# Rescheduling the side jobs of an attention pipeline: new order and slots for the first head pair's projections, and small slot moves in the steady-state lists

A Trainium2 kernel in raw Bass, reviewed for correctness before it was run.

## The reference

~~~python
import numpy as np
import jax
import jax.numpy as jnp
def _softmax(x, axis=-1):
    return jax.nn.softmax(x, axis=axis)
def _gelu(x):
    return jax.nn.gelu(x, approximate=True)
def _silu(x):
    return jax.nn.silu(x)
def _sigmoid(x):
    return jax.nn.sigmoid(x)
def _layernorm(x, axis=-1, eps=1e-05):
    m = jnp.mean(x, axis=axis, keepdims=True)
    v = jnp.var(x, axis=axis, keepdims=True)
    return (x - m) / jnp.sqrt(v + eps)
def _scatter_add(tgt, idx, src, axis=0):
    return tgt.at[idx].add(src)
def _segment_sum(src, seg, n):
    return jax.ops.segment_sum(src, seg, n)
kernel_name = 'mk_macaron_d1_jaxref_r8_7b8f40'
def setup_inputs(seed: int=0):
    np.random.seed(seed)
    _w = jnp.asarray
    def _L0_attn_setup():
        import jax, jax.numpy as jnp
        import numpy as np
        B, N, D = (2, 256, 128)
        H, DH = (16, 64)
        SOFTCLAMP = 50.0
        SCALE = DH ** (-0.5)
        key = jax.random.key(seed)
        ks = jax.random.split(key, 5)
        std = D ** (-0.5)
        return {'x': jax.random.normal(ks[0], (B, N, D), dtype=jnp.float32), 'Wq': jax.random.normal(ks[1], (H * DH, D), dtype=jnp.float32) * std, 'Wk': jax.random.normal(ks[2], (H * DH, D), dtype=jnp.float32) * std, 'Wv': jax.random.normal(ks[3], (H * DH, D), dtype=jnp.float32) * std, 'Wo': jax.random.normal(ks[4], (D, H * DH), dtype=jnp.float32) * std}
    _L0_attn_in = _L0_attn_setup()
    def _L0_ffn_setup():
        import jax, jax.numpy as jnp
        import numpy as np
        EPS = 1e-08
        def _ternary_linear(x, w):
            alpha = jnp.mean(jnp.abs(w))
            w_t = jnp.sign(w) * (jnp.abs(w) > 0.5 * alpha).astype(w.dtype)
            w_q = w + jax.lax.stop_gradient(w_t - w)
            d = x.shape[-1]
            rms = jnp.sqrt(jnp.sum(x * x, axis=-1, keepdims=True)) / jnp.sqrt(jnp.asarray(d, x.dtype))
            x_norm = x / (rms + EPS)
            return jnp.einsum('bsd,fd->bsf', x_norm, w_q)
        key = jax.random.key(seed)
        k1, k2, k3 = jax.random.split(key, 3)
        d_model, d_ff = (128, 512)
        B, S = (4, 512)
        x = jax.random.normal(k1, (B, S, d_model), dtype=jnp.float32)
        w_up = jax.random.normal(k2, (d_ff, d_model), dtype=jnp.float32) * 0.02
        w_down = jax.random.normal(k3, (d_model, d_ff), dtype=jnp.float32) * 0.02
        return {'x': x, 'w_up': w_up, 'w_down': w_down}
    _L0_ffn_in = _L0_ffn_setup()
    _d = {'L0_attn_x': _L0_attn_in['x'], 'L0_attn_Wq': _L0_attn_in['Wq'], 'L0_attn_Wk': _L0_attn_in['Wk'], 'L0_attn_Wv': _L0_attn_in['Wv'], 'L0_attn_Wo': _L0_attn_in['Wo'], 'L0_ffn_w_up': _L0_ffn_in['w_up'], 'L0_ffn_w_down': _L0_ffn_in['w_down']}
    _x0 = _d['L0_attn_x']
    _d['L0_attn_x'] = jax.random.normal(jax.random.fold_in(jax.random.key(seed), 1), (1, 2048, 128), dtype=_x0.dtype)
    del _x0
    return _d
def reference(L0_attn_x, L0_attn_Wq, L0_attn_Wk, L0_attn_Wv, L0_attn_Wo, L0_ffn_w_up, L0_ffn_w_down):
    def _L0_attn_ref(x, Wq, Wk, Wv, Wo):
        import jax, jax.numpy as jnp
        import numpy as np
        B, N, D = (2, 256, 128)
        H, DH = (16, 64)
        SOFTCLAMP = 50.0
        SCALE = DH ** (-0.5)
        b, n, _ = x.shape
        q = jnp.einsum('bnd,fd->bnf', x, Wq).reshape(b, n, H, DH).transpose(0, 2, 1, 3)
        k = jnp.einsum('bnd,fd->bnf', x, Wk).reshape(b, n, H, DH).transpose(0, 2, 1, 3)
        v = jnp.einsum('bnd,fd->bnf', x, Wv).reshape(b, n, H, DH).transpose(0, 2, 1, 3)
        sim = jnp.einsum('bhid,bhjd->bhij', q, k) * SCALE
        sim = SOFTCLAMP * jnp.tanh(sim / SOFTCLAMP)
        causal = jnp.tril(jnp.ones((n, n), dtype=bool))
        sim = jnp.where(causal, sim, jnp.finfo(sim.dtype).min)
        attn = jax.nn.softmax(sim, axis=-1)
        out = jnp.einsum('bhij,bhjd->bhid', attn, v)
        out = out.transpose(0, 2, 1, 3).reshape(b, n, H * DH)
        return jnp.einsum('bnf,df->bnd', out, Wo)
    def _L0_ffn_ref(x, w_up, w_down):
        import jax, jax.numpy as jnp
        import numpy as np
        EPS = 1e-08
        def _ternary_linear(x, w):
            alpha = jnp.mean(jnp.abs(w))
            w_t = jnp.sign(w) * (jnp.abs(w) > 0.5 * alpha).astype(w.dtype)
            w_q = w + jax.lax.stop_gradient(w_t - w)
            d = x.shape[-1]
            rms = jnp.sqrt(jnp.sum(x * x, axis=-1, keepdims=True)) / jnp.sqrt(jnp.asarray(d, x.dtype))
            x_norm = x / (rms + EPS)
            return jnp.einsum('bsd,fd->bsf', x_norm, w_q)
        h = jax.nn.gelu(_ternary_linear(x, w_up), approximate=False)
        return _ternary_linear(h, w_down)
    x = L0_attn_x
    x = x + 0.5 * _L0_ffn_ref(_layernorm(x, axis=-1), L0_ffn_w_up, L0_ffn_w_down)
    x = x + _L0_attn_ref(_layernorm(x, axis=-1), L0_attn_Wq, L0_attn_Wk, L0_attn_Wv, L0_attn_Wo)
    x = x + 0.5 * _L0_ffn_ref(_layernorm(x, axis=-1), L0_ffn_w_up, L0_ffn_w_down)
    return x
_drawn_inputs = setup_inputs
def setup_inputs(seed=0):
    import zlib
    import numpy as np
    out = dict(_drawn_inputs(seed))
    spreads = {}
    factors = {}
    for name, (base, spread) in spreads.items():
        noise = np.random.default_rng([zlib.crc32(name.encode()), seed]).standard_normal(out[name].shape)
        drawn = base * np.exp(spread * noise) if base else spread * noise
        out[name] = jnp.asarray(drawn.astype(out[name].dtype))
    for name, factor in factors.items():
        out[name] = (out[name] * factor).astype(out[name].dtype)
    return out
~~~

## The kernel before

This version passed the check below.

~~~python
from contextlib import ExitStack
import concourse.bass as bass
from concourse import mybir
ALU = mybir.AluOpType
ACT = mybir.ActivationFunctionType
F32 = mybir.dt.float32
F32R = mybir.dt.float32r
P = 128
CH = 512
TPC = CH // P
LEAD = 4
AHEAD = 2
PBUF = 5
ROT = 14
def causal_units(chunks):
    units = []
    for c in reversed(range(chunks)):
        units += [(c, TPC * c + k, P * k) for k in range(TPC)]
        units += [(c, jt, 0) for jt in reversed(range(TPC * c))]
    return units
def bass_macaron_block(nc: bass.Bass, x, wq, wk, wv, wo, w_up, w_down, out):
    _, N, D = x.shape
    F = w_up.shape[0]
    HDH = wq.shape[0]
    DH = 64
    PAIRS = HDH // P
    TILES = N // P
    CHUNKS = N // CH
    FT = F // P
    LN_EPS, RMS_EPS = 1e-5, 1e-8
    SOFTCLAMP = 50.0
    SCALE = DH ** -0.5
    assert D == P and N % CH == 0 and HDH % P == 0 and P == 2 * DH and F % P == 0 and CHUNKS == 4
    UNITS_OF = causal_units(CHUNKS)
    UNITS = len(UNITS_OF)
    first_unit = {c: min(u for u, x_ in enumerate(UNITS_OF) if x_[0] == c) for c in range(CHUNKS)}
    last_unit = {c: max(u for u, x_ in enumerate(UNITS_OF) if x_[0] == c) for c in range(CHUNKS)}
    rank = {c: CHUNKS - 1 - c for c in range(CHUNKS)}
    diag_rank = {}
    for u, (c, jt, _) in enumerate(UNITS_OF):
        if jt >= TPC * c:
            diag_rank[u] = len(diag_rank) + 1
    DIAGS = len(diag_rank)
    POOL_SUMS = (7, 9, 12, 14, 20, 22, 24, 26, 32, 34)
    JOBS = [
        (14, "WT", 0, 1), (15, "WoT", 0, 0), (16, "K", 3, 1), (18, "den", 3, 0), (19, "V", 3, 1), (21, "out", 3, 0),
        (22, "Q", 3, 1), (24, "K", 2, 1), (26, "V", 2, 1), (30, "den", 2, 0), (31, "K", 1, 1), (33, "out", 2, 0),
        (34, "V", 1, 1), (35, "Q", 2, 1), (37, "Q", 1, 1), (38, "den", 1, 0), (40, "K", 0, 1), (42, "den", 0, 0),
        (43, "out", 1, 0), (45, "V", 0, 1), (46, "out", 0, 0), (50, "Q", 0, 1),
    ]
    FIRST_JOBS = [(-1, "xa", 3, 0), (-1, "WT", 0, 0), (-1, "xa", 2, 0), (-1, "K", 3, 0), (-1, "Q", 3, 0),
                  (-1, "V", 3, 0), (-1, "K", 2, 0), (1, "xa", 1, 0), (2, "V", 2, 0), (3, "K", 1, 0), (4, "xa", 0, 0),
                  (6, "V", 1, 0), (7, "K", 0, 0), (9, "Q", 2, 0), (10, "V", 0, 0), (12, "Q", 1, 0), (13, "Q", 0, 0)]
    LAST_JOBS = [(15, "WoT", 0, 0), (18, "den", 3, 0), (21, "out", 3, 0), (24, "fin", 3, 0), (30, "den", 2, 0),
                 (33, "out", 2, 0), (36, "fin", 2, 0), (38, "den", 1, 0), (UNITS, "out", 1, 0), (UNITS, "den", 0, 0),
                 (UNITS, "fin", 1, 0), (UNITS, "out", 0, 0), (UNITS, "fin", 0, 0)]
    ORDER = list(reversed(range(CHUNKS)))
    CHAIN = {"K": 1, "Q": 1, "WT": 1, "den": 3}
    NJ, NFJ = len(JOBS), len(FIRST_JOBS)
    NC = sum(CHAIN.get(j[1], 0) for j in JOBS)
    NFC = sum(CHAIN.get(j[1], 0) for j in FIRST_JOBS)
    assert NJ % 2 == 0 and len(JOBS) == len(LAST_JOBS) + 9 and JOBS == sorted(JOBS, key=lambda j: j[0])
    with ExitStack() as ctx:
        def sb(name, shape, dt=F32):
            return ctx.enter_context(nc.sbuf_tensor(name, shape, dt))
        def sem(name):
            return ctx.enter_context(nc.semaphore(name))
        psum = ctx.enter_context(nc.psum_tensor("psum", [P, 8, CH], F32))
        ident = sb("ident", [P, P])
        ones = sb("ones", [P, P])
        causal = sb("causal", [P, 2, P])
        X = sb("X", [P, TILES, D])
        w_up_nat = sb("w_up_nat", [P, FT, D])
        w_dn_nat = sb("w_dn_nat", [P, F])
        tern_neg = sb("tern_neg", [P, F])
        w_up_t = sb("w_up_t", [P, F], F32R)
        w_dn_t = sb("w_dn_t", [P, FT, D], F32R)
        abs_sum = sb("abs_sum", [P, 2])
        thr = sb("thr", [P, 4])
        stats = sb("stats", [P, TILES, 6])
        mv = sb("mv", [P, TILES, 2])
        root_in = sb("root_in", [P, 2, TILES])
        root_out = sb("root_out", [P, 2, TILES])
        small = sb("small", [P, TILES])
        scale_t = sb("scale_t", [P, TILES])
        shift_t = sb("shift_t", [P, TILES])
        xn = sb("xn", [P, 4, TPC, D])
        xaT = sb("xaT", [P, N])
        yT = sb("yT", [P, N])
        Qs = sb("Qs", [P, 2, N], F32R)
        K1 = sb("K1", [P, 2, N], F32R)
        K2 = sb("K2", [P, 2, N], F32R)
        V = sb("V", [P, TILES, P])
        clamped = sb("clamped", [P, 2, 2, CH])
        probs = sb("probs", [P, PBUF, 2, CH])
        psums = sb("psums", [P, 2, 2, CH])
        den_t = sb("den_t", [P, CH])
        den_r = sb("den_r", [P, CH // 32])
        den_b = sb("den_b", [P, CH])
        rden = sb("rden", [P, CH])
        OT = sb("OT", [P, 2, CH])
        raw_qkv = sb("raw_qkv", [P, 3, D])
        raw_o = sb("raw_o", [P, P])
        WTh = sb("WTh", [P, 2, P], F32R)
        WTl = sb("WTl", [P, 2, P], F32R)
        WvT = sb("WvT", [P, P])
        xah = sb("xah", [P, N], F32R)
        xal = sb("xal", [P, N], F32R)
        WoT = sb("WoT", [P, D])
        xh = K1[:, 0, 0:2 * CH].rearrange("p (b n) -> p b n", b=2)
        xl = K1[:, 1, 0:2 * CH].rearrange("p (b n) -> p b n", b=2)
        hh, hl = ([T[:, part, :].rearrange("p (f n) -> p f n", f=FT) for T in (Qs, K2)] for part in range(2))
        h = probs[:, 0:4, :, :].rearrange("p a b n -> p (a b) n").rearrange("p (b f) n -> p b f n", b=2)
        hsq = [clamped[:, :, :, :].rearrange("p a b n -> p (a b) n"), psums[:, :, :, :].rearrange("p a b n -> p (a b) n")]
        consts_ready = sem("consts_ready")
        x_loaded = [sem(f"x_loaded{c}") for c in range(CHUNKS)]
        ffn_w_loaded = sem("ffn_w_loaded")
        vstep = sem("vstep")
        gstep = sem("gstep")
        abs_summed = sem("abs_summed")
        thr_summed = sem("thr_summed")
        tern_ready = sem("tern_ready")
        tern_turned = sem("tern_turned")
        tern_stored = sem("tern_stored")
        root_asked = sem("root_asked")
        root_done = sem("root_done")
        xn_ready = sem("xn_ready")
        xn_turned = sem("xn_turned")
        xh_ready = sem("xh_ready")
        xl_ready = sem("xl_ready")
        up_done = sem("up_done")
        gelu_done = sem("gelu_done")
        sq_done = sem("sq_done")
        h_split = sem("h_split")
        down_done = sem("down_done")
        ss_done = sem("ss_done")
        yT_stored = sem("yT_stored")
        y_turned = sem("y_turned")
        x_updated = sem("x_updated")
        yT_cleared = sem("yT_cleared")
        scale_ready = sem("scale_ready")
        xa_ready = sem("xa_ready")
        xah_stored = sem("xah_stored")
        xaT_stored = sem("xaT_stored")
        raw_loaded = sem("raw_loaded")
        raw_o_loaded = sem("raw_o_loaded")
        side_done = sem("side_done")
        side_taken = sem("side_taken")
        vchain = sem("vchain")
        k_swapped = sem("k_swapped")
        scored = sem("scored")
        clamp_done = sem("clamp_done")
        exp_done = sem("exp_done")
        masked = sem("masked")
        summed = sem("summed")
        pv_done = sem("pv_done")
        normed = sem("normed")
        out_stored = sem("out_stored")
        x_v = x[0].rearrange("(t p) d -> p t d", p=P)
        out_v = out[0].rearrange("(t p) d -> p t d", p=P)
        wqkv_rows = [w.rearrange("(a p) d -> a p d", p=P) for w in (wq, wk, wv)]
        wo_cols = wo.rearrange("d (a f) -> a d f", f=P)
        def S(slot):
            return psum[:, 2 * slot:2 * slot + 2, :]
        def O(q):
            return psum[:, 4 + q % 2, :]
        def side(i, first=False):
            return psum[:, 6 + (i if first else i + NFJ) % 2, :]
        Y_BANK, SS_BANK = psum[:, 6, :], psum[:, 7, :]
        block = ctx.enter_context(nc.Block())
        @block.sync
        def _(sp):
            for c in range(CHUNKS):
                sp.dma_start(X[:, TPC * c:TPC * (c + 1), :], x_v[:, TPC * c:TPC * (c + 1), :]).then_inc(x_loaded[c], 16)
            def load_qkv(pair):
                for i, w in enumerate(wqkv_rows):
                    sp.dma_start(raw_qkv[:, i, :], w[pair]).then_inc(raw_loaded, 16)
            def swap_k(pair, c, taken):
                sp.wait_ge(side_taken, taken)
                sp.wait_ge(k_swapped, (pair * CHUNKS + rank[c]) * 32)
                cols = slice(CH * c, CH * (c + 1))
                sp.dma_start(K2[DH:P, :, cols].bitcast(F32), K1[0:DH, :, cols].bitcast(F32)).then_inc(k_swapped, 16)
                sp.dma_start(K2[0:DH, :, cols].bitcast(F32), K1[DH:P, :, cols].bitcast(F32)).then_inc(k_swapped, 16)
            load_qkv(0)
            sp.dma_start(raw_o[:, :], wo_cols[0]).then_inc(raw_o_loaded, 16)
            for i, (_, kind, c, _) in enumerate(FIRST_JOBS):
                if kind == "K":
                    swap_k(0, c, i + 1)
            with sp.Fori(0, PAIRS - 1) as p:
                load_qkv(p + 1)
                for i, (_, kind, c, nxt) in enumerate(JOBS):
                    if kind == "K":
                        swap_k(p + 1, c, p * NJ + NFJ + i + 1)
                    if kind == "WoT":
                        sp.wait_ge(side_taken, p * NJ + NFJ + i + 1)
                        sp.dma_start(raw_o[:, :], wo_cols[p + 1]).then_inc(raw_o_loaded, 16)
            for r, c in enumerate(ORDER):
                sp.wait_ge(x_updated, CHUNKS + 1 + r)
                sp.dma_start(out_v[:, TPC * c:TPC * (c + 1), :], X[:, TPC * c:TPC * (c + 1), :]).then_inc(out_stored, 16)
            sp.wait_ge(out_stored, 16 * CHUNKS)
        @block.tensor
        def _(pe):
            pe.wait_ge(consts_ready, 3)
            pe.wait_ge(abs_summed, 4)
            pe.matmul(SS_BANK[:, 0:2], ones[:, :], abs_sum[:, :], start=True, stop=True).then_inc(thr_summed, 1)
            pe.wait_ge(tern_ready, 2)
            for f in range(FT):
                pe.transpose(psum[:, 0, P * f:P * (f + 1)], w_up_nat[:, f, :], ident[:, :])
            for f in range(FT):
                last = pe.transpose(psum[:, 1, P * f:P * (f + 1)], w_dn_nat[:, P * f:P * (f + 1)], ident[:, :])
            last.then_inc(tern_turned, 1)
            pe.wait_ge(tern_stored, 2)
            def turn_xn(n, free):
                pe.wait_ge(xn_ready, n + 1)
                if free is not None:
                    pe.wait_ge(*free)
                for t in range(TPC):
                    last = pe.transpose(psum[:, n % 2, P * t:P * (t + 1)], xn[:, n % 2, t, :], ident[:, :])
                last.then_inc(xn_turned, 1)
            def ffn(k):
                b = CHUNKS * k
                def turn(c):
                    n = b + c
                    turn_xn(n, (xl_ready, b + c - 1) if c >= 2 else None)
                turn(0)
                for c in range(CHUNKS):
                    if c + 1 < CHUNKS:
                        turn(c + 1)
                    pe.wait_ge(xl_ready, b + c + 1)
                    pe.wait_ge(xh_ready, b + c + 1)
                    for f in range(FT):
                        if c > 0:
                            pe.wait_ge(gelu_done, FT * (b + c - 1) + f + 1)
                        bank = psum[:, 2 + f, :]
                        w = w_up_t[:, P * f:P * (f + 1)]
                        pe.matmul(bank, w, xh[:, c % 2, :], start=True, stop=False)
                        pe.matmul(bank, w, xl[:, c % 2, :], start=False, stop=True).then_inc(up_done, 1)
                    if c > 0:
                        down(b, c - 1)
                    if c > 1:
                        sum_h(b, c - 2)
                down(b, CHUNKS - 1)
                sum_h(b, CHUNKS - 2)
                sum_h(b, CHUNKS - 1)
                for r in range(CHUNKS):
                    turn_y(b, r)
            def down(b, c):
                if c > 0:
                    pe.wait_ge(yT_stored, b + c)
                for f in range(FT):
                    pe.wait_ge(h_split, FT * (b + c) + f + 1)
                    w = w_dn_t[:, f, :]
                    pe.matmul(Y_BANK, w, hh[c % 2][:, f, :], start=(f == 0), stop=False)
                    last = pe.matmul(Y_BANK, w, hl[c % 2][:, f, :], start=False, stop=(f == FT - 1))
                last.then_inc(down_done, 1)
            def sum_h(b, c):
                pe.wait_ge(gstep, 3 * (b + c + 1))
                for t in range(TPC):
                    i = TPC * c + t
                    last = pe.matmul(SS_BANK[:, i:i + 1], hsq[c % 2][:, 0, P * t:P * (t + 1)], ones[:, 0:1],
                                     start=True, stop=True)
                last.then_inc(ss_done, 1)
            def turn_y(b, r):
                c = ORDER[r]
                pe.wait_ge(yT_stored, b + c + 1)
                if r >= 2:
                    pe.wait_ge(x_updated, b + r - 1)
                turn_tokens(psum[:, r % 2, :], c).then_inc(y_turned, 1)
            def turn_tokens(bank, c):
                for t in range(TPC):
                    last = pe.transpose(bank[:, P * t:P * (t + 1)],
                                        yT[:, CH * c + P * t:CH * c + P * (t + 1)], ident[:, :])
                return last
            ffn(0)
            def job(i_in, base, entry, pair, first=False):
                _, kind, c, _ = entry
                bank = side(i_in, first)
                cols = slice(CH * c, CH * (c + 1))
                if not first:
                    pe.wait_ge(side_taken, base + i_in - 1)
                elif i_in > 1:
                    pe.wait_ge(side_taken, i_in - 1)
                if kind in "KQ":
                    w = slice("QK".index(kind), "QK".index(kind) + 1)
                    pe.matmul(bank, WTh[:, w, :], xah[:, cols], start=True, stop=False)
                    pe.matmul(bank, WTh[:, w, :], xal[:, cols], start=False, stop=False)
                    last = pe.matmul(bank, WTl[:, w, :], xah[:, cols], start=False, stop=True)
                elif kind == "V":
                    for t in range(TPC):
                        a = CH * c + P * t
                        last = pe.matmul(bank[:, P * t:P * (t + 1)], xaT[:, a:a + P], WvT[:, :],
                                         start=True, stop=True)
                elif kind == "WT":
                    pe.wait_ge(raw_loaded, (pair + 1) * 48)
                    for i in range(3):
                        last = pe.transpose(bank[:, P * i:P * (i + 1)], raw_qkv[:, i, :], ident[:, :])
                elif kind == "WoT":
                    pe.wait_ge(raw_o_loaded, (pair + 1) * 16)
                    last = pe.transpose(bank[:, 0:P], raw_o[:, :], ident[:, :])
                elif kind == "xa":
                    pe.wait_ge(xa_ready, rank[c] + 1)
                    for t in range(TPC):
                        last = pe.transpose(bank[:, P * t:P * (t + 1)], xn[:, rank[c], t, :], ident[:, :])
                elif kind == "fin":
                    out_i = next(i for i, e in enumerate(LAST_JOBS) if e[1:3] == ("out", c))
                    pe.wait_ge(side_taken, base + out_i + 1)
                    last = turn_tokens(bank, c)
                elif kind == "den":
                    pe.wait_ge(summed, pair * UNITS + last_unit[c] + 1)
                    for a in range(2):
                        last = pe.matmul(bank[DH * a:DH * (a + 1), :], ones[:, 0:DH], psums[:, rank[c] % 2, a, :],
                                         start=True, stop=True)
                elif kind == "out":
                    pe.wait_ge(normed, pair * CHUNKS + rank[c] + 1)
                    last = pe.matmul(bank, WoT[:, :], OT[:, rank[c] % 2, :], start=True, stop=True)
                last.then_inc(side_done, 1)
            def first_use(jt, c):
                return jt % TPC == (0 if jt >= TPC * c else TPC - 1)
            def score(pair, u, need=None, fresh=False):
                c, jt, off = UNITS_OF[u]
                slot = u % 2
                if not (fresh and u < 2):
                    pe.wait_ge(clamp_done, pair * UNITS + u - 1)
                if need is not None:
                    pe.wait_ge(side_taken, need)
                if c == CHUNKS - 1 and first_use(jt, c):
                    pe.wait_ge(k_swapped, (pair * CHUNKS + rank[jt // TPC] + 1) * 32)
                for a in range(2):
                    o = S(slot)[:, a, off:CH]
                    q = Qs[:, a, CH * c + off:CH * (c + 1)]
                    pe.matmul(o, K1[:, a, P * jt:P * (jt + 1)], q, start=True, stop=False)
                    last = pe.matmul(o, K2[:, a, P * jt:P * (jt + 1)], q, start=False, stop=True)
                last.then_inc(scored, 1)
            def attend(pair, u, need=None, fresh=False):
                c, jt, off = UNITS_OF[u]
                first, last_one = u == first_unit[c], u == last_unit[c]
                if u in diag_rank:
                    pe.wait_ge(masked, pair * DIAGS + diag_rank[u])
                else:
                    pe.wait_ge(exp_done, pair * UNITS + u + 1)
                if first and not fresh and rank[c] != 1:
                    pe.wait_ge(normed, pair * CHUNKS + rank[c] - 1)
                if need is not None:
                    pe.wait_ge(side_taken, need)
                for a in range(2):
                    o = O(rank[c])[DH * a:DH * (a + 1), off:CH]
                    last = pe.matmul(o, V[:, jt, DH * a:DH * (a + 1)], probs[:, u % PBUF, a, off:CH],
                                     start=first, stop=last_one)
                last.then_inc(pv_done, 1)
            def two_slots(pair, s, jobs, base):
                now = [(i, e) for i, e in enumerate(jobs) if e[0] in (s, s + 1)]
                for i, e in now:
                    if e[1] == "den":
                        job(i, base, e, pair)
                for u in (s + LEAD, s + LEAD + 1):
                    if u < UNITS:
                        score(pair, u)
                    elif jobs is not LAST_JOBS:
                        score(pair + 1, u - UNITS)
                for i, e in now:
                    if e[1] != "den":
                        job(i, base, e, pair + 1 if e[3] else pair)
                for v in (s, s + 1):
                    attend(pair + v // UNITS, v % UNITS)
            def first_two_slots(s):
                for u in (s + LEAD, s + LEAD + 1):
                    score(0, u, score_needs(u), True)
                for i, e in enumerate(FIRST_JOBS):
                    if e[0] in (s, s + 1):
                        job(i, 0, e, 0, first=True)
                for v in (s, s + 1):
                    attend(0, v, after("V", UNITS_OF[v][1] // TPC), True)
            def after(kind, c):
                return 1 + next(i for i, e in enumerate(FIRST_JOBS) if e[1:3] == (kind, c))
            def score_needs(u):
                c, jt, _ = UNITS_OF[u]
                return max(after("K", jt // TPC), after("Q", c))
            for i, e in enumerate(FIRST_JOBS):
                if e[0] < 0:
                    job(i, 0, e, 0, first=True)
            for u in range(LEAD):
                score(0, u, score_needs(u), fresh=True)
            for s in range(0, ROT, 2):
                first_two_slots(s)
            with pe.Fori(0, PAIRS - 1) as p:
                for s in range(ROT, ROT + UNITS, 2):
                    two_slots(p, s, JOBS, p * NJ + NFJ)
            for s in range(ROT, UNITS, 2):
                two_slots(PAIRS - 1, s, LAST_JOBS, (PAIRS - 1) * NJ + NFJ)
            for i, e in enumerate(LAST_JOBS):
                if e[0] >= UNITS:
                    job(i, (PAIRS - 1) * NJ + NFJ, e, PAIRS - 1)
            ffn(1)
        @block.scalar
        def _(act):
            def roots(n):
                act.wait_ge(root_asked, n + 1)
                act.activation(root_out[:, :, :], root_in[:, :, :], ACT.Sqrt).then_inc(root_done, 1)
            def high_part(b, c):
                act.wait_ge(xn_turned, b + c + 1)
                if c >= 2:
                    act.wait_ge(up_done, FT * (b + c - 1))
                act.copy(xh[:, c % 2, :], psum[:, c % 2, :]).then_inc(xh_ready, 1)
            def ffn(k):
                b = CHUNKS * k
                high_part(b, 0)
                for c in range(CHUNKS):
                    if c + 1 < CHUNKS:
                        high_part(b, c + 1)
                    for f in range(FT):
                        act.wait_ge(up_done, FT * (b + c) + f + 1)
                        if c >= 2:
                            act.wait_ge(h_split, FT * (b + c - 2) + f + 1)
                            act.wait_ge(sq_done, FT * (b + c - 2) + f + 1)
                        act.activation(h[:, c % 2, f, :], psum[:, 2 + f, :], ACT.Gelu).then_inc(gelu_done, 1)
                    if c > 0:
                        store_y(b, c - 1)
                    for f in range(FT):
                        act.wait_ge(gelu_done, FT * (b + c) + f + 1)
                        if c >= 2 and f == 0:
                            act.wait_ge(ss_done, b + c - 1)
                        o = hsq[c % 2][:, f, :]
                        act.activation(o, h[:, c % 2, f, :], ACT.Square).then_inc(sq_done, 1)
                store_y(b, CHUNKS - 1)
            def store_y(b, c):
                act.wait_ge(down_done, b + c + 1)
                act.copy(yT[:, CH * c:CH * (c + 1)], Y_BANK).then_inc(yT_stored, 1)
            act.dma_start(w_up_nat[:, :, :], w_up.rearrange("(t p) d -> p t d", p=P)).then_inc(ffn_w_loaded, 16)
            act.dma_start(w_dn_nat[:, :], w_down).then_inc(ffn_w_loaded, 16)
            roots(0)
            ffn(0)
            roots(1)
            roots(2)
            def normalise_xa(r):
                act.wait_ge(scale_ready, 1)
                for t in range(TPC):
                    i = TPC * ORDER[r] + t
                    ins = act.activation(xn[:, r, t, :], X[:, i, :], ACT.Identity, bias=shift_t[:, i:i + 1],
                                         scale=scale_t[:, i:i + 1])
                ins.then_inc(xa_ready, 1)
            def store_xa(r):
                i = next(i for i, e in enumerate(FIRST_JOBS) if e[1:3] == ("xa", ORDER[r]))
                cols = slice(CH * ORDER[r], CH * (ORDER[r] + 1))
                act.wait_ge(side_done, i + 1)
                act.copy(xah[:, cols], side(i, True)).then_inc(xah_stored, 1)
                act.copy(xaT[:, cols], side(i, True)).then_inc(xaT_stored, 1)
            normalise_xa(0)
            normalise_xa(1)
            store_xa(0)
            normalise_xa(2)
            store_xa(1)
            def clamp(pair, u, fresh=False):
                c, jt, off = UNITS_OF[u]
                act.wait_ge(scored, pair * UNITS + u + 1)
                if not (fresh and u < 2):
                    act.wait_ge(exp_done, pair * UNITS + u - 1)
                act.activation(clamped[:, u % 2, :, off:CH], S(u % 2)[:, :, off:CH], ACT.Tanh,
                               scale=SCALE / SOFTCLAMP).then_inc(clamp_done, 1)
            def exps(pair, u, fresh=False):
                c, jt, off = UNITS_OF[u]
                act.wait_ge(clamp_done, pair * UNITS + u + 1)
                if not (fresh and u < PBUF):
                    act.wait_ge(pv_done, pair * UNITS + u + 1 - PBUF)
                    act.wait_ge(summed, pair * UNITS + u + 1 - PBUF)
                act.activation(probs[:, u % PBUF, :, off:CH], clamped[:, u % 2, :, off:CH], ACT.Exp,
                               scale=SOFTCLAMP).then_inc(exp_done, 1)
            def slot(pair, s, fresh=False, last=False):
                if s + 1 < UNITS:
                    clamp(pair, s + 1, fresh)
                elif not last:
                    clamp(pair + 1, s + 1 - UNITS)
                exps(pair + s // UNITS, s % UNITS, fresh)
            clamp(0, 0, True)
            for s in range(ROT):
                slot(0, s, True)
                if s == 0:
                    normalise_xa(3)
                elif s == 2:
                    store_xa(2)
                elif s == 6:
                    store_xa(3)
            with act.Fori(0, PAIRS - 1) as p:
                for s in range(ROT, ROT + UNITS):
                    slot(p, s)
            for s in range(ROT, UNITS):
                slot(PAIRS - 1, s, last=True)
            roots(3)
            ffn(1)
            roots(4)
        @block.gpsimd
        def _(pool):
            pool.memset(ones[:, :], 1.0).then_inc(consts_ready, 1)
            pool.memset(ident[:, :], 0.0).then_inc(consts_ready, 1)
            pool.wait_ge(consts_ready, 2)
            pool.affine_select(out=ident[:, :], in_=ident[:, :], pattern=[[-1, P]], compare_op=ALU.not_equal,
                               fill=1.0, base=0, channel_multiplier=1).then_inc(consts_ready, 1)
            pool.memset(causal[:, :, :], 1.0).then_inc(consts_ready, 1)
            pool.wait_ge(consts_ready, 4)
            pool.affine_select(out=causal[:, :, :], in_=causal[:, :, :], pattern=[[0, 2], [1, P]],
                               compare_op=ALU.is_ge, fill=0.0, base=0, channel_multiplier=-1).then_inc(consts_ready, 1)
            pool.wait_ge(consts_ready, 5)
            def sum_squares(k):
                for c in range(CHUNKS):
                    n = CHUNKS * k + c
                    sq = hsq[c % 2]
                    pool.wait_ge(sq_done, FT * (n + 1))
                    pool.tensor_tensor(sq[:, 0, :], sq[:, 0, :], sq[:, 1, :], ALU.add).then_inc(gstep, 1)
                    pool.tensor_tensor(sq[:, 2, :], sq[:, 2, :], sq[:, 3, :], ALU.add).then_inc(gstep, 1)
                    pool.wait_ge(gstep, 3 * n + 2)
                    pool.tensor_tensor(sq[:, 0, :], sq[:, 0, :], sq[:, 2, :], ALU.add).then_inc(gstep, 1)
            def mask(pair, u):
                c, jt, off = UNITS_OF[u]
                pool.wait_ge(exp_done, pair * UNITS + u + 1)
                tile = probs[:, u % PBUF, :, off:off + P]
                pool.tensor_tensor(tile, tile, causal[:, :, :], ALU.mult).then_inc(masked, 1)
            def add_probs(pair, u):
                c = UNITS_OF[u][0]
                pool.wait_ge(exp_done, pair * UNITS + u + 1)
                pool.wait_ge(summed, pair * UNITS + u)
                total = psums[:, rank[c] % 2, :, :]
                pool.tensor_tensor(total, total, probs[:, u % PBUF, :, :], ALU.add).then_inc(summed, 1)
            sum_squares(0)
            def slot(pair, u):
                if u in diag_rank:
                    mask(pair, u)
                if u in POOL_SUMS:
                    add_probs(pair, u)
            for s in range(ROT):
                slot(0, s)
            with pool.Fori(0, PAIRS - 1) as p:
                for s in range(ROT, ROT + UNITS):
                    slot(p + s // UNITS, s % UNITS)
            for s in range(ROT, UNITS):
                slot(PAIRS - 1, s)
            sum_squares(1)
        @block.vector
        def _(dve):
            steps = [0]
            def step(ins):
                steps[0] += 1
                ins.then_inc(vstep, 1)
                dve.wait_ge(vstep, steps[0])
            def ternary():
                dve.wait_ge(ffn_w_loaded, 32)
                w_up_flat = w_up_nat[:, :, :].rearrange("p t d -> p (t d)")
                for i, w in enumerate((w_up_flat, w_dn_nat[:, :])):
                    dve.scalar_tensor_tensor(tern_neg[:, :], w, -1.0, w, ALU.mult, ALU.max).then_inc(abs_summed, 1)
                    dve.wait_ge(abs_summed, 2 * i + 1)
                    dve.tensor_reduce(abs_sum[:, i:i + 1], tern_neg[:, :], mybir.AxisListType.X,
                                      ALU.add).then_inc(abs_summed, 1)
                    dve.wait_ge(abs_summed, 2 * i + 2)
                dve.wait_ge(thr_summed, 1)
                dve.tensor_scalar(thr[:, 0:2], SS_BANK[:, 0:2], 0.5 / (F * D), None, ALU.mult)
                step(dve.tensor_scalar(thr[:, 2:4], SS_BANK[:, 0:2], -0.5 / (F * D), None, ALU.mult))
                for i, w in enumerate((w_up_flat, w_dn_nat[:, :])):
                    step(dve.tensor_scalar(tern_neg[:, :], w, thr[:, 2 + i:3 + i], None, ALU.is_lt))
                    dve.scalar_tensor_tensor(w, w, thr[:, i:i + 1], tern_neg[:, :], ALU.is_gt,
                                             ALU.subtract).then_inc(tern_ready, 1)
                    dve.wait_ge(tern_ready, i + 1)
                dve.wait_ge(tern_turned, 1)
                dve.tensor_copy(w_up_t[:, :], psum[:, 0, :]).then_inc(tern_stored, 1)
                dve.tensor_copy(w_dn_t[:, :, :].rearrange("p t d -> p (t d)"), psum[:, 1, :]).then_inc(tern_stored, 1)
                dve.memset(yT[:, :], 0.0).then_inc(yT_cleared, 1)
            def statistics(c):
                for t in range(TPC * c, TPC * (c + 1)):
                    ins = dve.bn_stats(stats[:, t, :], X[:, t, :])
                step(ins)
                for t in range(TPC * c, TPC * (c + 1)):
                    ins = dve.bn_aggr(mv[:, t, :], stats[:, t, :])
                step(ins)
            def norm_scale(n, with_rms):
                step(dve.tensor_scalar(root_in[:, 0, :], mv[:, :, 1], LN_EPS, None, ALU.add))
                if with_rms:
                    step(dve.reciprocal(small[:, :], root_in[:, 0, :]))
                    ins = dve.tensor_tensor(root_in[:, 1, :], small[:, :], mv[:, :, 1], ALU.mult)
                else:
                    ins = dve.tensor_copy(root_in[:, 1, :], root_in[:, 0, :])
                ins.then_inc(root_asked, 1)
                if n == 0:
                    ternary()
                dve.wait_ge(root_done, n + 1)
                if with_rms:
                    step(dve.scalar_tensor_tensor(small[:, :], root_out[:, 1, :], RMS_EPS, root_out[:, 0, :],
                                                  ALU.add, ALU.mult))
                    step(dve.reciprocal(scale_t[:, :], small[:, :]))
                else:
                    step(dve.reciprocal(scale_t[:, :], root_out[:, 0, :]))
            def normalise(n, c):
                if n >= 2:
                    dve.wait_ge(xn_turned, n - 1)
                for t in range(TPC):
                    i = TPC * c + t
                    ins = dve.tensor_scalar(xn[:, n % 2, t, :], X[:, i, :], mv[:, i, 0:1], scale_t[:, i:i + 1],
                                            ALU.subtract, ALU.mult)
                ins.then_inc(xn_ready, 1)
            def low_part(b, c):
                dve.wait_ge(xh_ready, b + c + 1)
                if c >= 2:
                    dve.wait_ge(up_done, FT * (b + c - 1))
                dve.tensor_tensor(xl[:, c % 2, :], psum[:, c % 2, :], xh[:, c % 2, :].bitcast(F32),
                                  ALU.subtract).then_inc(xl_ready, 1)
            def ffn(k, n_root):
                b = CHUNKS * k
                normalise(b, 0)
                normalise(b + 1, 1)
                low_part(b, 0)
                for c in range(CHUNKS):
                    if c + 1 < CHUNKS:
                        low_part(b, c + 1)
                    if c + 2 < CHUNKS:
                        normalise(b + c + 2, c + 2)
                    if c > 0:
                        dve.wait_ge(down_done, b + c)
                    for f in range(FT):
                        dve.wait_ge(gelu_done, FT * (b + c) + f + 1)
                        step(dve.tensor_copy(hh[c % 2][:, f, :], h[:, c % 2, f, :]))
                        dve.tensor_tensor(hl[c % 2][:, f, :], h[:, c % 2, f, :], hh[c % 2][:, f, :].bitcast(F32),
                                          ALU.subtract).then_inc(h_split, 1)
                dve.wait_ge(ss_done, b + CHUNKS)
                dve.tensor_scalar(root_in[:, 0, :], SS_BANK[:, 0:TILES], 1.0 / F, None,
                                  ALU.mult).then_inc(root_asked, 1)
                dve.wait_ge(root_done, n_root + 1)
                step(dve.tensor_scalar(small[:, :], root_out[:, 0, :], RMS_EPS, 2.0, ALU.add, ALU.mult))
                step(dve.reciprocal(scale_t[:, :], small[:, :]))
                for r, c in enumerate(ORDER):
                    dve.wait_ge(y_turned, b + r + 1)
                    for t in range(TPC):
                        i = TPC * c + t
                        ins = dve.scalar_tensor_tensor(X[:, i, :], psum[:, r % 2, P * t:P * (t + 1)],
                                                       scale_t[:, i:i + 1], X[:, i, :], ALU.mult, ALU.add)
                    ins.then_inc(x_updated, 1)
                    if k == 0:
                        dve.wait_ge(x_updated, r + 1)
                        statistics(c)
            for c in range(CHUNKS):
                dve.wait_ge(x_loaded[c], 16)
                statistics(c)
            norm_scale(0, True)
            ffn(0, 1)
            norm_scale(2, False)
            dve.wait_ge(vstep, steps[0])
            dve.scalar_tensor_tensor(shift_t[:, :], mv[:, :, 0], -1.0, scale_t[:, :], ALU.mult,
                                     ALU.mult).then_inc(scale_ready, 1)
            dve.memset(yT[:, :], 0.0).then_inc(yT_cleared, 1)
            def split(bank, c, T, chain):
                cols = slice(CH * c, CH * (c + 1))
                lo, hi = slice(0, DH), slice(DH, P)
                dve.tensor_copy(T[lo, 0, cols], bank[lo, :])
                dve.tensor_copy(T[hi, 1, cols], bank[hi, :]).then_inc(vchain, 1)
                dve.wait_ge(vchain, chain + 1)
                dve.tensor_tensor(T[hi, 0, cols], bank[lo, :], T[lo, 0, cols].bitcast(F32), ALU.subtract)
                return dve.tensor_tensor(T[lo, 1, cols], bank[hi, :], T[hi, 1, cols].bitcast(F32), ALU.subtract)
            def last_use(pair, units):
                return (pair - 1) * UNITS + units
            def take(i, base, entry, pair, chain, first=False):
                _, kind, c, _ = entry
                bank = side(i, first)
                cols = slice(CH * c, CH * (c + 1))
                dve.wait_ge(side_done, base + i + 1)
                if kind == "K":
                    if not first:
                        dve.wait_ge(scored, last_use(pair, first_unit[c] + TPC))
                    split(bank, c, K1, chain).then_inc(side_taken, 1)
                elif kind == "Q":
                    if not first:
                        dve.wait_ge(scored, last_use(pair, last_unit[c] + 1))
                    split(bank, c, Qs, chain).then_inc(side_taken, 1)
                elif kind == "V":
                    if not first:
                        dve.wait_ge(pv_done, last_use(pair, first_unit[c] + TPC))
                    dve.tensor_copy(V[:, TPC * c:TPC * (c + 1), :].rearrange("p t f -> p (t f)"),
                                    bank).then_inc(side_taken, 1)
                elif kind == "WT":
                    qk = bank[:, 0:2 * P].rearrange("p (i f) -> p i f", i=2)
                    dve.tensor_copy(WTh[:, :, :], qk).then_inc(vchain, 1)
                    dve.tensor_copy(WvT[:, :], bank[:, 2 * P:3 * P])
                    dve.wait_ge(vchain, chain + 1)
                    dve.tensor_tensor(WTl[:, :, :], qk, WTh[:, :, :].bitcast(F32), ALU.subtract).then_inc(side_taken, 1)
                elif kind == "xa":
                    dve.wait_ge(xah_stored, rank[c] + 1)
                    dve.wait_ge(xaT_stored, rank[c] + 1)
                    dve.tensor_tensor(xal[:, cols], bank, xah[:, cols].bitcast(F32), ALU.subtract).then_inc(side_taken, 1)
                elif kind == "fin":
                    x_c = X[:, TPC * c:TPC * (c + 1), :].rearrange("p t d -> p (t d)")
                    dve.tensor_tensor(x_c, bank, x_c, ALU.add).then_inc(side_taken, 1)
                    dve.wait_ge(side_taken, base + i + 1)
                    statistics(c)
                elif kind == "WoT":
                    dve.tensor_copy(WoT[:, :], bank[:, 0:P]).then_inc(side_taken, 1)
                elif kind == "den":
                    dve.transpose(den_t[:, :], bank).then_inc(side_taken, 1)
                    dve.wait_ge(side_taken, base + i + 1)
                    own = den_t[:, :].rearrange("p (b k) -> p b k", k=32)
                    dve.reciprocal(den_r[:, :], own[:, :, 0]).then_inc(vchain, 1)
                    dve.wait_ge(vchain, chain + 1)
                    dve.tensor_copy(den_b[:, :].rearrange("p (b k) -> p b k", k=32),
                                    den_r[:, :].unsqueeze(2).broadcast_to([P, CH // 32, 32])).then_inc(vchain, 1)
                    dve.wait_ge(vchain, chain + 2)
                    dve.transpose(rden[:, :], den_b[:, :]).then_inc(vchain, 1)
                    dve.wait_ge(vchain, chain + 3)
                    dve.wait_ge(pv_done, pair * UNITS + last_unit[c] + 1)
                    dve.tensor_tensor(OT[:, rank[c] % 2, :], O(rank[c]), rden[:, :], ALU.mult).then_inc(normed, 1)
                elif kind == "out":
                    dve.tensor_tensor(yT[:, cols], bank, yT[:, cols], ALU.add).then_inc(side_taken, 1)
            def add_probs(pair, u):
                c, jt, off = UNITS_OF[u]
                if u in POOL_SUMS:
                    return
                if u in diag_rank:
                    dve.wait_ge(masked, pair * DIAGS + diag_rank[u])
                else:
                    dve.wait_ge(exp_done, pair * UNITS + u + 1)
                dve.wait_ge(summed, pair * UNITS + u)
                total = psums[:, rank[c] % 2, :, off:CH]
                new = probs[:, u % PBUF, :, off:CH]
                if u == first_unit[c]:
                    dve.tensor_copy(total, new).then_inc(summed, 1)
                else:
                    dve.tensor_tensor(total, total, new, ALU.add).then_inc(summed, 1)
            def chain_before(jobs, i):
                return sum(CHAIN.get(e[1], 0) for e in jobs[:i])
            def slot(pair, s, jobs, base, chain):
                for i, e in enumerate(jobs):
                    if e[0] == s:
                        take(i, base, e, pair + 1 if e[3] else pair, chain + chain_before(jobs, i))
                u = s + AHEAD
                if u < UNITS:
                    add_probs(pair, u)
                elif jobs is not LAST_JOBS:
                    add_probs(pair + 1, u - UNITS)
            for s in range(-1, ROT):
                for i, e in enumerate(FIRST_JOBS):
                    if e[0] == s:
                        take(i, 0, e, 0, chain_before(FIRST_JOBS, i), first=True)
                if s == -1:
                    for u in range(AHEAD):
                        add_probs(0, u)
                else:
                    add_probs(0, s + AHEAD)
            with dve.Fori(0, PAIRS - 1) as p:
                for s in range(ROT, ROT + UNITS):
                    slot(p, s, JOBS, p * NJ + NFJ, p * NC + NFC)
            for s in range(ROT, UNITS + ROT):
                slot(PAIRS - 1, s, LAST_JOBS, (PAIRS - 1) * NJ + NFJ, (PAIRS - 1) * NC + NFC)
            norm_scale(3, True)
            ffn(1, 4)
_INS = ["L0_attn_x", "L0_attn_Wq", "L0_attn_Wk", "L0_attn_Wv", "L0_attn_Wo", "L0_ffn_w_up", "L0_ffn_w_down"]
def kernel(**inputs):
    import numpy as _np
    import concourse.bacc as _bacc
    from concourse import mybir as _mybir
    from concourse.bass_utils import run_bass_kernel_spmd as _run
    nc = _bacc.Bacc("TRN2", target_bir_lowering=False, num_devices=1)
    arrays, args = {}, []
    for name in _INS:
        a = _np.ascontiguousarray(inputs[name])
        arrays[f"in_{name}_dram"] = a
        args.append(nc.dram_tensor(f"in_{name}_dram", a.shape, _mybir.dt.from_np(a.dtype), kind="ExternalInput").ap())
    shape = tuple(inputs["L0_attn_x"].shape)
    args.append(nc.dram_tensor("out_0_dram", shape, _mybir.dt.float32, kind="ExternalOutput").ap())
    bass_macaron_block(nc, *args)
    r = _run(nc, [arrays], core_ids=[0])
    return r.results[0]["out_0_dram"]
~~~

## The change

The start of attention projects K, Q and V for the first head pair through two alternating PSUM side banks, interleaved with score slots. The change moves the normalised x of chunk 1 and K for chunk 1 into the prologue. The last chunk's x and K then follow in slots 0 to 3, so that scores find their K ready earlier and the scalar engine has less to do between its clamps and exps. In the steady-state lists the WoT turn and the first K projection each move one slot later, which leaves slots 14 and 15 to the WT turn alone.

~~~diff
--- before.py
+++ after.py
@@ -42,17 +42,17 @@
             diag_rank[u] = len(diag_rank) + 1
     DIAGS = len(diag_rank)
     POOL_SUMS = (7, 9, 12, 14, 20, 22, 24, 26, 32, 34)
     JOBS = [
-        (14, "WT", 0, 1), (15, "WoT", 0, 0), (16, "K", 3, 1), (18, "den", 3, 0), (19, "V", 3, 1), (21, "out", 3, 0),
+        (14, "WT", 0, 1), (16, "WoT", 0, 0), (17, "K", 3, 1), (18, "den", 3, 0), (19, "V", 3, 1), (21, "out", 3, 0),
         (22, "Q", 3, 1), (24, "K", 2, 1), (26, "V", 2, 1), (30, "den", 2, 0), (31, "K", 1, 1), (33, "out", 2, 0),
         (34, "V", 1, 1), (35, "Q", 2, 1), (37, "Q", 1, 1), (38, "den", 1, 0), (40, "K", 0, 1), (42, "den", 0, 0),
         (43, "out", 1, 0), (45, "V", 0, 1), (46, "out", 0, 0), (50, "Q", 0, 1),
     ]
     FIRST_JOBS = [(-1, "xa", 3, 0), (-1, "WT", 0, 0), (-1, "xa", 2, 0), (-1, "K", 3, 0), (-1, "Q", 3, 0),
-                  (-1, "V", 3, 0), (-1, "K", 2, 0), (1, "xa", 1, 0), (2, "V", 2, 0), (3, "K", 1, 0), (4, "xa", 0, 0),
-                  (6, "V", 1, 0), (7, "K", 0, 0), (9, "Q", 2, 0), (10, "V", 0, 0), (12, "Q", 1, 0), (13, "Q", 0, 0)]
-    LAST_JOBS = [(15, "WoT", 0, 0), (18, "den", 3, 0), (21, "out", 3, 0), (24, "fin", 3, 0), (30, "den", 2, 0),
+                  (-1, "K", 2, 0), (-1, "xa", 1, 0), (-1, "V", 3, 0), (-1, "K", 1, 0), (0, "xa", 0, 0),
+                  (2, "V", 2, 0), (3, "K", 0, 0), (6, "V", 1, 0), (9, "Q", 2, 0), (10, "V", 0, 0), (12, "Q", 1, 0), (13, "Q", 0, 0)]
+    LAST_JOBS = [(16, "WoT", 0, 0), (18, "den", 3, 0), (21, "out", 3, 0), (24, "fin", 3, 0), (30, "den", 2, 0),
                  (33, "out", 2, 0), (36, "fin", 2, 0), (38, "den", 1, 0), (UNITS, "out", 1, 0), (UNITS, "den", 0, 0),
                  (UNITS, "fin", 1, 0), (UNITS, "out", 0, 0), (UNITS, "fin", 0, 0)]
     ORDER = list(reversed(range(CHUNKS)))
     CHAIN = {"K": 1, "Q": 1, "WT": 1, "den": 3}
@@ -448,8 +448,10 @@
             normalise_xa(1)
             store_xa(0)
             normalise_xa(2)
             store_xa(1)
+            normalise_xa(3)
+            store_xa(2)
             def clamp(pair, u, fresh=False):
                 c, jt, off = UNITS_OF[u]
                 act.wait_ge(scored, pair * UNITS + u + 1)
                 if not (fresh and u < 2):
@@ -472,13 +474,9 @@
                 exps(pair + s // UNITS, s % UNITS, fresh)
             clamp(0, 0, True)
             for s in range(ROT):
                 slot(0, s, True)
-                if s == 0:
-                    normalise_xa(3)
-                elif s == 2:
-                    store_xa(2)
-                elif s == 6:
+                if s == 2:
                     store_xa(3)
             with act.Fori(0, PAIRS - 1) as p:
                 for s in range(ROT, ROT + UNITS):
                     slot(p, s)
~~~

## The check

The check is the build for the chip, then a run in the instruction-level simulator with its race detector on. The run must end, and the outputs must be finite and agree with the reference within bounds. The ways it can end:

A. it passes
B. a data race: two accesses to the same memory (SBUF, PSUM or DRAM) that nothing orders, a PSUM bank conflict among them
C. a semaphore race: a wait that different increments can meet, or an increment or clear that is not ordered with a wait and can change what the wait sees
D. deadlock or hang: instructions wait on each other for ever, whether the build finds the cycle, the simulator stops, or the run times out
E. NaN or inf turns up in an output or on the way
F. wrong values: finite, but they differ from the reference by more than the check allows
G. a read of memory that was never written or still holds another tile's data, or an access out of bounds
H. the build refuses the kernel: no space, an operand or instruction that the hardware rules do not allow, or a check of the builder such as low-precision accumulation
I. the chip stops the program with an error

## The review, before the run

**Job numbering.** `FIRST_JOBS` still has 17 entries: four xa, one WT, and four each of K, Q and V. `NFJ` stays 17 and `NFC` stays 9. `JOBS` and `LAST_JOBS` keep their order, lengths (22 and 13) and sorting, so the asserts hold. Bases, bank parity and `vchain` offsets are as before. The slots in `FIRST_JOBS` never decrease, so PE issue order and DVE take order both equal index order, as counting on `side_done` and `side_taken` requires. Other indices come from `after` and `next(...)`, so they follow the list.

**Side banks 6 and 7.** Job i writes bank 6 + i%2 after `pe.wait_ge(side_taken, i_in - 1)`, so job i-2 has been taken. For xa jobs, ACT reads the bank twice. DVE reads it only after `xah_stored` and `xaT_stored`, then increments `side_taken`. PE, ACT and DVE therefore never meet in one bank, the collision the Trainium skill's PSUM page warns of. Job 16 uses bank 6 and loop job 0 uses bank 7, so alternation continues.

**Operands of the moved jobs.**
- K2 is job 5 and waits for 4 takes. xa2 is job 2, taken at count 3. Safe.
- xa1 is job 6 and needs `xa_ready` 3, which `normalise_xa(2)` supplies.
- V3 is job 7 and waits for 6. xaT of chunk 3 and WvT were ready by count 2.
- K1 is job 8 and waits for 7, exactly the take of xa1 that writes `xal`. This is the tightest of the prologue and it holds.
- xa0 is job 9 and needs `xa_ready` 4. `normalise_xa(3)` now precedes `store_xa(2)`.
- K0 is job 11 and waits for 10, exactly the take of xa0.

**Deadlock in the prologue.** ACT blocks in `store_xa(2)` until `side_done` 7 before its first clamp. PE reaches job 6 without any clamp, because scores come after job 8. Job 8 needs take 6, which needs `store_xa(2)`. The chain has no cycle.

**Deadlock around `store_xa(3)`.** This place deserves the least trust. It follows ACT slot 2 and waits for `side_done` 10, which is job 9. PE issues job 9 after scores 4 and 5. Score 5 needs `clamp_done` 4, that is clamp(3), issued inside ACT slot 2 before the store. Exps 0 to 2 have no wait on PV or sums. Score 6 needs clamp(4), after the store, but job 9 precedes score 6. DVE's take 9 blocks before add_probs(2), and nothing up to the store needs that sum; exps(5) needs only sum 0 and PV 0. It closes.

**Later first slots.** Scores 8 and 9 need take 9 (K1). Attends 4 to 7 need take 11 (V2), attends 8 to 11 take 13 (V1), and scores 12 to 15 take 12 (K0). Each producing job is issued earlier on PE and taken by DVE without waiting on those consumers.

**K swaps.** SP meets K3, K2, K1, K0 in that order, matching `rank`, so the waits of 0, 32, 64 and 96 on `k_swapped` are consistent. Scores at u = 0, 4, 8 and 12 wait for 32, 64, 96 and 128.

**Steady state.** PE at s=16 issues scores 20 and 21, then WoT (index 1) and K3 (index 2). K3 waits for `base+1`, so WTh and WTl are stored. At s=18 den waits for `base+2`, WoT's take in DVE slot 16, already fed by PE. V3 waits for K3's take in slot 17. Score 21 needs clamp(19), behind exps(17), which needs 13 PVs and sums. All are available.

WoT is overwritten only after its `side_done`, which follows the previous pair's last out matmul. Out 3 waits for `base+4`, so WoT is taken. In `LAST_JOBS` out 3 waits for `base+1`, again the WoT take. `raw_o` is reloaded only after that take. Q1 and Q0 of pair 0 are covered by the `side_taken` waits at s=14 and s=16, well before score 28 at s=24.

**Buffers and numerics.** `xn` has a separate slot per rank; slot 3 has no other user. X, scale_t and shift_t are final after `scale_ready`. Arithmetic, shapes and dtypes do not change.

Chances: A 93%, B 2%, C 1%, D 2%, E 0.3%, F 1%, G 0.3%, H 0.3%, I 0.1%.
Forecast: A.

## The result

The version passed the check.

## An earlier try

An earlier version of this change failed with a data race:

~~~text
RaceCondition: Single-core race (core 0)
READ(WTh) without proper synchronization with prior op WRITE(WTh) which is DVE instruction #214, but this READ is only synchronized with DVE instructions through #212.
Prior Instruction I-3161 : DVE TensorCopy wait:S[side_done]>=R[DVE_tmp_3158] out=[dt.float32r@WTh_set:[[256, 128], [1, 256]]] in=[dt.float32@psum_set+3584:[[4096, 128], [1, 256]]]  update:S[vchain]++1
Current Instruction I-639 :  PE Matmult wait:S[side_taken]>=R[PE_tmp_636] out=[dt.float32@psum_set+3072:[[4096, 128], [1, 512]]] in=[dt.float32r@xah_set+1536:[[2048, 128], [1, 512]], dt.float32r@WTh_set+128:[[256, 128], [1, 128]]] start_tensor_calc=True stop_tensor_calc=False tile_size=(128, 128) tile_position=(0, 0) 
~~~

From that version to this one:

~~~diff
--- before.py
+++ after.py
@@ -43,7 +43,7 @@
     DIAGS = len(diag_rank)
     POOL_SUMS = (7, 9, 12, 14, 20, 22, 24, 26, 32, 34)
     JOBS = [
-        (14, "WT", 0, 1), (16, "K", 3, 1), (17, "WoT", 0, 0), (18, "den", 3, 0), (19, "V", 3, 1), (21, "out", 3, 0),
+        (14, "WT", 0, 1), (16, "WoT", 0, 0), (17, "K", 3, 1), (18, "den", 3, 0), (19, "V", 3, 1), (21, "out", 3, 0),
         (22, "Q", 3, 1), (24, "K", 2, 1), (26, "V", 2, 1), (30, "den", 2, 0), (31, "K", 1, 1), (33, "out", 2, 0),
         (34, "V", 1, 1), (35, "Q", 2, 1), (37, "Q", 1, 1), (38, "den", 1, 0), (40, "K", 0, 1), (42, "den", 0, 0),
         (43, "out", 1, 0), (45, "V", 0, 1), (46, "out", 0, 0), (50, "Q", 0, 1),
@@ -51,7 +51,7 @@
     FIRST_JOBS = [(-1, "xa", 3, 0), (-1, "WT", 0, 0), (-1, "xa", 2, 0), (-1, "K", 3, 0), (-1, "Q", 3, 0),
                   (-1, "K", 2, 0), (-1, "xa", 1, 0), (-1, "V", 3, 0), (-1, "K", 1, 0), (0, "xa", 0, 0),
                   (2, "V", 2, 0), (3, "K", 0, 0), (6, "V", 1, 0), (9, "Q", 2, 0), (10, "V", 0, 0), (12, "Q", 1, 0), (13, "Q", 0, 0)]
-    LAST_JOBS = [(17, "WoT", 0, 0), (18, "den", 3, 0), (21, "out", 3, 0), (24, "fin", 3, 0), (30, "den", 2, 0),
+    LAST_JOBS = [(16, "WoT", 0, 0), (18, "den", 3, 0), (21, "out", 3, 0), (24, "fin", 3, 0), (30, "den", 2, 0),
                  (33, "out", 2, 0), (36, "fin", 2, 0), (38, "den", 1, 0), (UNITS, "out", 1, 0), (UNITS, "den", 0, 0),
                  (UNITS, "fin", 1, 0), (UNITS, "out", 0, 0), (UNITS, "fin", 0, 0)]
     ORDER = list(reversed(range(CHUNKS)))
~~~

## Which parts matter

Each of these was run through the same check:

- the change without its part at lines 46 to 46 (from `(14, "WT", 0, 1), (15, "WoT", 0, 0), (16, "K", 3, 1), (18, "den", 3, 0`) of the kernel before: passed the check
- the change without its part at lines 52 to 54 (from `(-1, "V", 3, 0), (-1, "K", 2, 0), (1, "xa", 1, 0), (2, "V", 2, 0), (3,`) of the kernel before: deadlocked ("DeadlockException: Deadlock detected! / simulate(): machine quiescent with 15 timeline(s) still parked — deadlock: /   core 0 I-1755: parked on SemWait { wait: SyncWait { sync_type: semaphore, id: 135, ant_name: Some("side_done"), wait_mode: sem_ge_imm, wait_value: Some(8), wait_reg: None }, receive_overhead_ns: 8 }")
- the change without its part at lines 452 to 452 (from `def clamp(pair, u, fresh=False):`) of the kernel before: deadlocked ("DeadlockException: Deadlock detected! / simulate(): machine quiescent with 18 timeline(s) still parked — deadlock: /   core 0 I-1750: parked on SemWait { wait: SyncWait { sync_type: semaphore, id: 139, ant_name: Some("scored"), wait_mode: sem_ge_imm, wait_value: Some(1), wait_reg: None }, receive_overhead_ns: 8 }")

## Why

**The rule that carries it.** Outside the prologue, PE waits in `job` with `pe.wait_ge(side_taken, base + i_in - 1)`. Job i therefore runs after the takes of jobs 0 to i-2 of its list up to their `side_taken` increment (in a den's take that is the first instruction, so `OT` is not covered), and the take of job i-1 is not covered. A job that reads what another job's take writes must stand at least two indices after it, unless another wait orders the two, as `normed` does for out and the extra `side_taken` wait does for fin. `FIRST_JOBS` has the same rule: `pe.wait_ge(side_taken, i_in - 1)`.

**WT and K in the steady state.** This is where the earlier try broke. It had WT at index 0, K at index 1 and WoT at index 2. K then waited for `base + 0`, which is met before WT's take.

The tool text fits. The write copies from `psum_set+3584`, bank 7, where index 0 lands. The read is the matmul into `psum_set+3072`, bank 6, with `WTh_set+128`, the K half. It was ordered only after DVE instruction #212, and the write is #214.

The two slots between 14 and 16 did not help. Score 21, issued before K, reaches back through clamp(19) and exps(17) to 13 sums, while DVE takes WT in slot 14, after `add_probs` of unit 15.

In the passing version WoT stands at index 1 and K at index 2. K waits for `base + 1`, the final WT increment, which follows both the `WTh` and `WTl` writes. The run without the line 46 part also passed: there WoT and K have slots 15 and 16 but the same indices. So index order decides, and the slot move is not needed for the pass.

**The moved first jobs.** K of chunk 1 is job 8 and waits for 7 takes, the last of them xa of chunk 1 (job 6). K of chunk 0 is job 11 and waits for 10, the last being xa of chunk 0 (job 9). Both sit exactly two indices behind their source. One place nearer would leave `xal` unordered by this wait (not run).

**`store_xa(2)` before the first clamp.** ACT now waits there for `side_done` 7, which is job 6, and PE issues job 6 before any score.

- With the old `FIRST_JOBS`, ACT's wait stands before `clamp(0, 0, True)` and asks for `side_done` 8, job 7. On PE, job 7 stands after score 2, which waits for `clamp_done` 1. ACT waits for PE's job 7, and PE waits for ACT's clamp. The run shows the wait for 8. DVE also waits for 8 in take 7, but it is stopped earlier, in `add_probs(0, 0)`.
- Without the ACT lines at 452, `normalise_xa(3)` and `store_xa(2)` are called nowhere, because their old places are removed. PE's job 8, before the first score, waits for take 6. DVE in take 6 waits for `xah_stored` 3, which only `store_xa(3)`, behind the first clamps, is left to raise. ACT waits in its first clamp for `scored` 1, as the run reports.

The new list and the new ACT lines thus need each other.

**`store_xa(3)`.** ACT waits for `side_done` 10 after slot 2. On PE, job 9 stands after score 5, which needs `clamp_done` 4, that is clamp(3), issued inside slot 2. After slot 1 the same line would close a cycle by count (not run).

**Not settled.** The `LAST_JOBS` line was left out only together with `FIRST_JOBS`, and the removal of the old ACT branches was never left out alone. No run shows whether the new schedule is faster.

## On a chip

No run on a chip is shown, so neither a gain in time nor the results there are settled. The ScalarE page of the Trainium skill gives a measured `exp` error of up to 165 ULP, and nothing shown says how closely the simulator's Tanh, Exp and Gelu follow the chip's tables.

## The review in hindsight

The forecast was right. The deciding step was "K3 waits for `base+1`, so WTh and WTl are stored": the earlier try, with K one index closer to WT, raced at exactly that read.

The review also found the other exact fits, "exactly the take of xa1 that writes `xal`" and the same for xa0, and it walked the ACT prologue with numbers. The two deadlock runs confirm that `store_xa(2)` and the order of `FIRST_JOBS` hold each other up.

It gave the least trust to `store_xa(3)`. By count that place has no slot to spare: one slot earlier a cycle closes. So the suspicion was reasonable, though no run moves it. Its phrase "the tightest of the prologue" for K1 leaves out a tie: K of chunk 3 (job 3) against WT (job 1), which the change did not move, is just as tight. K0 against xa0 is too, in the slots after the prologue. The WT to K distance in `JOBS` is also exactly two indices, and the review gave it one sentence without calling it tight.

## What to carry to other kernels

When a job list is reordered and each job waits for "all but the last take", check every producer and consumer by list index: the consumer must stand at least two places later, unless a wait of its own covers that take. A gap in time slots is not itself a wait, as the race on `WTh` two slots after its writer's slot shows. When work moves ahead of a pipeline's first step on one engine, check that the engine feeding it issues that work before its own first wait on the pipeline, and move both sides together.
